# Regrouping the dt copy in DRAM, its store and its broadcast reload, with one semaphore per scan slot

A Trainium2 kernel in raw Bass, reviewed for correctness before it was run.

## The reference

~~~python
import numpy as np
import jax
import jax.numpy as jnp
def _softmax(x, axis=-1):
    return jax.nn.softmax(x, axis=axis)
def _gelu(x):
    return jax.nn.gelu(x, approximate=True)
def _silu(x):
    return jax.nn.silu(x)
def _sigmoid(x):
    return jax.nn.sigmoid(x)
def _layernorm(x, axis=-1, eps=1e-05):
    m = jnp.mean(x, axis=axis, keepdims=True)
    v = jnp.var(x, axis=axis, keepdims=True)
    return (x - m) / jnp.sqrt(v + eps)
def _scatter_add(tgt, idx, src, axis=0):
    return tgt.at[idx].add(src)
def _segment_sum(src, seg, n):
    return jax.ops.segment_sum(src, seg, n)
kernel_name = 'mk_hybrid_d1_jaxref_r4_f501b4'
def setup_inputs(seed: int=0):
    np.random.seed(seed)
    _w = jnp.asarray
    def _L0_attn_a_setup():
        import jax, jax.numpy as jnp
        import numpy as np
        D_MODEL = 256
        D_STATE = 16
        DT_RANK = 64
        DT_MIN = 0.001
        DT_MAX = 0.1
        key = jax.random.key(seed)
        ks = jax.random.split(key, 7)
        B, S = (2, 512)
        return {'x': jax.random.normal(ks[0], (B, S, D_MODEL), jnp.float32), 'w_in': jax.random.normal(ks[1], (D_MODEL, D_MODEL), jnp.float32) / np.sqrt(D_MODEL).astype(np.float32), 'w_x': jax.random.normal(ks[2], (D_MODEL, DT_RANK + 2 * D_STATE), jnp.float32) / np.sqrt(D_MODEL).astype(np.float32), 'w_dt': jax.random.normal(ks[3], (DT_RANK, D_MODEL), jnp.float32) / np.sqrt(DT_RANK).astype(np.float32), 'b_dt': jnp.zeros((D_MODEL,), jnp.float32), 'A_log': jax.random.normal(ks[5], (D_MODEL, D_STATE), jnp.float32) * 0.5, 'Dp': jax.random.normal(ks[6], (D_MODEL,), jnp.float32)}
    _L0_attn_a_in = _L0_attn_a_setup()
    def _L0_attn_b_setup():
        import jax, jax.numpy as jnp
        import numpy as np
        from jax import lax
        N_EMBD = 256
        N_HEAD = 16
        HEAD_DIM = N_EMBD // N_HEAD
        EPS = 1e-06
        B, T = (4, 512)
        def _feature_map(x):
            return jax.nn.elu(x) + 1.0
        key = jax.random.key(seed)
        ks = jax.random.split(key, 5)
        scale = 1.0 / np.sqrt(N_EMBD)
        return {'x': jax.random.normal(ks[0], (B, T, N_EMBD), jnp.float32), 'W_attn': jax.random.normal(ks[1], (N_EMBD, 3 * N_EMBD), jnp.float32) * scale, 'b_attn': jax.random.normal(ks[2], (3 * N_EMBD,), jnp.float32) * 0.01, 'W_proj': jax.random.normal(ks[3], (N_EMBD, N_EMBD), jnp.float32) * scale, 'b_proj': jax.random.normal(ks[4], (N_EMBD,), jnp.float32) * 0.01}
    _L0_attn_b_in = _L0_attn_b_setup()
    def _L0_ffn_setup():
        import jax, jax.numpy as jnp
        import numpy as np
        BLOCK = 16
        _GRID = jnp.array([0.0, 0.5, 1.0, 1.5, 2.0, 3.0, 4.0, 6.0], dtype=jnp.float32)
        _MID = jnp.array([0.25, 0.75, 1.25, 1.75, 2.5, 3.5, 5.0], dtype=jnp.float32)
        def fp4_quant_dequant(x):
            shape = x.shape
            xb = x.reshape(shape[:-1] + (shape[-1] // BLOCK, BLOCK))
            scale = jnp.max(jnp.abs(xb), axis=-1, keepdims=True) / 6.0
            scale = jnp.maximum(scale, jnp.float32(1e-12))
            xn = xb / scale
            idx = jnp.searchsorted(_MID, jnp.abs(xn))
            q = _GRID[idx] * jnp.sign(xn) * scale
            return q.reshape(shape)
        def fp4_linear(x, w):
            xq = fp4_quant_dequant(x)
            wq = fp4_quant_dequant(w)
            return jnp.einsum('bsk,nk->bsn', xq, wq)
        key = jax.random.key(seed)
        k1, k2, k3, k4 = jax.random.split(key, 4)
        H, I = (256, 704)
        x = jax.random.normal(k1, (4, 1024, H), dtype=jnp.float32)
        w_gate = jax.random.normal(k2, (I, H), dtype=jnp.float32) * 0.02
        w_up = jax.random.normal(k3, (I, H), dtype=jnp.float32) * 0.02
        w_down = jax.random.normal(k4, (H, I), dtype=jnp.float32) * 0.02
        return {'x': x, 'w_gate': w_gate, 'w_up': w_up, 'w_down': w_down}
    _L0_ffn_in = _L0_ffn_setup()
    _d = {'L0_attn_a_x': _L0_attn_a_in['x'], 'L0_attn_a_w_in': _L0_attn_a_in['w_in'], 'L0_attn_a_w_x': _L0_attn_a_in['w_x'], 'L0_attn_a_w_dt': _L0_attn_a_in['w_dt'], 'L0_attn_a_b_dt': _L0_attn_a_in['b_dt'], 'L0_attn_a_A_log': _L0_attn_a_in['A_log'], 'L0_attn_a_Dp': _L0_attn_a_in['Dp'], 'L0_attn_b_W_attn': _L0_attn_b_in['W_attn'], 'L0_attn_b_b_attn': _L0_attn_b_in['b_attn'], 'L0_attn_b_W_proj': _L0_attn_b_in['W_proj'], 'L0_attn_b_b_proj': _L0_attn_b_in['b_proj'], 'L0_ffn_w_gate': _L0_ffn_in['w_gate'], 'L0_ffn_w_up': _L0_ffn_in['w_up'], 'L0_ffn_w_down': _L0_ffn_in['w_down']}
    _x0 = _d['L0_attn_a_x']
    _d['L0_attn_a_x'] = jax.random.normal(jax.random.fold_in(jax.random.key(seed), 1), (16, 512, 256), dtype=_x0.dtype)
    del _x0
    return _d
def reference(L0_attn_a_x, L0_attn_a_w_in, L0_attn_a_w_x, L0_attn_a_w_dt, L0_attn_a_b_dt, L0_attn_a_A_log, L0_attn_a_Dp, L0_attn_b_W_attn, L0_attn_b_b_attn, L0_attn_b_W_proj, L0_attn_b_b_proj, L0_ffn_w_gate, L0_ffn_w_up, L0_ffn_w_down):
    def _L0_attn_a_ref(x, w_in, w_x, w_dt, b_dt, A_log, Dp):
        import jax, jax.numpy as jnp
        import numpy as np
        D_MODEL = 256
        D_STATE = 16
        DT_RANK = 64
        DT_MIN = 0.001
        DT_MAX = 0.1
        x_in = jnp.einsum('bsd,de->bse', x, w_in)
        proj = jnp.einsum('bsd,dp->bsp', x_in, w_x)
        dt_low, Bm, Cm = jnp.split(proj, [DT_RANK, DT_RANK + D_STATE], axis=-1)
        dt = jax.nn.softplus(jnp.einsum('bsr,rd->bsd', dt_low, w_dt) + b_dt) * (DT_MAX - DT_MIN) + DT_MIN
        A = -jnp.exp(A_log)
        b, s, d = x.shape
        h0 = jnp.zeros((b, d, D_STATE), x.dtype)
        dt_tm = jnp.swapaxes(dt, 0, 1)
        u_tm = jnp.swapaxes(x_in, 0, 1)
        B_tm = jnp.swapaxes(Bm, 0, 1)
        C_tm = jnp.swapaxes(Cm, 0, 1)
        def step(h, inp):
            dtt, ut, bt, ct = inp
            dA = dtt[:, :, None] * A
            barA = jnp.exp(dA)
            inp_term = jnp.einsum('bdn,bn,bd->bn', dA, bt, ut)
            h = barA * h + inp_term[:, None, :]
            y = jnp.einsum('bdn,bn->bd', h, ct) + Dp * ut
            return (h, y)
        _, ys = jax.lax.scan(step, h0, (dt_tm, u_tm, B_tm, C_tm))
        return jnp.swapaxes(ys, 0, 1)
    def _L0_attn_b_ref(x, W_attn, b_attn, W_proj, b_proj):
        import jax, jax.numpy as jnp
        import numpy as np
        from jax import lax
        N_EMBD = 256
        N_HEAD = 16
        HEAD_DIM = N_EMBD // N_HEAD
        EPS = 1e-06
        B, T = (4, 512)
        def _feature_map(x):
            return jax.nn.elu(x) + 1.0
        Bb, Tt, C = x.shape
        qkv = x @ W_attn + b_attn
        q, k, v = jnp.split(qkv, 3, axis=-1)
        def to_heads(t):
            return t.reshape(Bb, Tt, N_HEAD, HEAD_DIM).transpose(1, 0, 2, 3)
        q = _feature_map(to_heads(q))
        k = _feature_map(to_heads(k))
        v = to_heads(v)
        def step(carry, inp):
            kv, ksum = carry
            qt, kt, vt = inp
            kv = kv + kt[..., :, None] * vt[..., None, :]
            ksum = ksum + kt
            num = jnp.einsum('bhi,bhij->bhj', qt, kv)
            den = jnp.einsum('bhi,bhi->bh', qt, ksum)[..., None] + EPS
            return ((kv, ksum), num / den)
        init = (jnp.zeros((Bb, N_HEAD, HEAD_DIM, HEAD_DIM), x.dtype), jnp.zeros((Bb, N_HEAD, HEAD_DIM), x.dtype))
        _, y = lax.scan(step, init, (q, k, v))
        y = y.transpose(1, 0, 2, 3).reshape(Bb, Tt, C)
        return y @ W_proj + b_proj
    def _L0_ffn_ref(x, w_gate, w_up, w_down):
        import jax, jax.numpy as jnp
        import numpy as np
        BLOCK = 16
        _GRID = jnp.array([0.0, 0.5, 1.0, 1.5, 2.0, 3.0, 4.0, 6.0], dtype=jnp.float32)
        _MID = jnp.array([0.25, 0.75, 1.25, 1.75, 2.5, 3.5, 5.0], dtype=jnp.float32)
        def fp4_quant_dequant(x):
            shape = x.shape
            xb = x.reshape(shape[:-1] + (shape[-1] // BLOCK, BLOCK))
            scale = jnp.max(jnp.abs(xb), axis=-1, keepdims=True) / 6.0
            scale = jnp.maximum(scale, jnp.float32(1e-12))
            xn = xb / scale
            idx = jnp.searchsorted(_MID, jnp.abs(xn))
            q = _GRID[idx] * jnp.sign(xn) * scale
            return q.reshape(shape)
        def fp4_linear(x, w):
            xq = fp4_quant_dequant(x)
            wq = fp4_quant_dequant(w)
            return jnp.einsum('bsk,nk->bsn', xq, wq)
        gate = fp4_linear(x, w_gate)
        y = fp4_linear(x, w_up)
        h = jax.nn.silu(gate) * y
        return fp4_linear(h, w_down)
    x = L0_attn_a_x
    x = x + _L0_attn_a_ref(_layernorm(x, axis=-1), L0_attn_a_w_in, L0_attn_a_w_x, L0_attn_a_w_dt, L0_attn_a_b_dt, L0_attn_a_A_log, L0_attn_a_Dp)
    x = x + _L0_ffn_ref(_layernorm(x, axis=-1), L0_ffn_w_gate, L0_ffn_w_up, L0_ffn_w_down)
    x = x + _L0_attn_b_ref(_layernorm(x, axis=-1), L0_attn_b_W_attn, L0_attn_b_b_attn, L0_attn_b_W_proj, L0_attn_b_b_proj)
    x = x + _L0_ffn_ref(_layernorm(x, axis=-1), L0_ffn_w_gate, L0_ffn_w_up, L0_ffn_w_down)
    return x
_drawn_inputs = setup_inputs
def setup_inputs(seed=0):
    import zlib
    import numpy as np
    out = dict(_drawn_inputs(seed))
    spreads = {'L0_attn_a_b_dt': (0.0, 0.1)}
    factors = {'L0_attn_b_W_attn': 8.0,
     'L0_attn_b_b_attn': 8.0,
     'L0_attn_b_W_proj': 8.0,
     'L0_attn_b_b_proj': 8.0,
     'L0_ffn_w_gate': 8.0,
     'L0_ffn_w_up': 8.0,
     'L0_ffn_w_down': 8.0}
    for name, (base, spread) in spreads.items():
        noise = np.random.default_rng([zlib.crc32(name.encode()), seed]).standard_normal(out[name].shape)
        drawn = base * np.exp(spread * noise) if base else spread * noise
        out[name] = jnp.asarray(drawn.astype(out[name].dtype))
    for name, factor in factors.items():
        out[name] = (out[name] * factor).astype(out[name].dtype)
    return out
~~~

## The kernel before

This version passed the check below.

Parts that the change does not touch are left out, as marked.

~~~python
import math
from contextlib import ExitStack
import concourse.bass as bass
from concourse import mybir
ALU = mybir.AluOpType
ACT = mybir.ActivationFunctionType
AX = mybir.AxisListType
F32 = mybir.dt.float32
U32 = mybir.dt.uint32
BF16 = mybir.dt.bfloat16
P = 128
NB, T, D = 16, 512, 256
TILES = T // P
DH = D // P
NS, RANK = 16, 64
F = 704
SPLIT = ((0, 512), (512, F))
FK = -(-F // P)
FROWS, FTILES = 88, F // 88
QB = 16
HEADS, HD = 16, 16
HG = P // HD
VW = HD + 1
VP = 32
SETS = HEADS * VP // P
PARTS = 3
DT_MIN, DT_MAX = 0.001, 0.1
DT_SPAN = DT_MAX - DT_MIN
LN_EPS, DEN_EPS = 1e-5, 1e-6
BEATS = 2 * NS
SLOTS = 5
HALVES = NS * DH
N_SETUP_POOL = 34
PIECES = 8
TURNS = PIECES + 4
HEAD_BEAT = 1.0
HEAD = {
# ... lines 38 to 93 left out
PARTS_AT = {"P": (0, 0, 1), "M": (32, 1, 32), "Q": (33, 2, 16), "D": (32, 2, 16), "G": (32, 4, 8), "S": (48.95, 16, 2), "Y": (65.0, 1, 2), "R1": (66, 3, 4), "R2": (95.7, 7, 4)}
GAPS = {(0, 'G'): 0.248, (1, 'P'): -115.496, (0, 'Y'): 0.441, (1, 'G'): -0.078, (0, 'R1'): 0.017, (1, 'Y'): -1.677, (0, 'R2'): -0.036, (1, 'R1'): 0.006, (1, 'R2'): -0.011, (14, 'P'): -4.863, (14, 'G'): -0.008, (15, 'P'): 31.34, (14, 'Y'): 2.205, (15, 'G'): -0.061, (14, 'R1'): 0.057, (15, 'Y'): 2.0, (14, 'R2'): -0.034, (15, 'R1'): -0.105, (15, 'R2'): 0.382, (0, 'M'): 0.012, (0, 'S'): 8.461, (1, 'M'): 0.003, (1, 'S'): 0.388, (14, 'M'): -0.006, (14, 'S'): -0.172, (15, 'M'): -0.001, (15, 'S'): 0.629, (0, 'Q'): -0.047, (1, 'Q'): 0.047, (14, 'Q'): -0.064, (15, 'Q'): 0.032, (0, 'D'): 0.123, (1, 'D'): 0.152, (14, 'D'): -0.063, (15, 'D'): -0.136}
QUARTER = {
# ... lines 97 to 220 left out
SHIFT = {
# ... lines 222 to 427 left out
TIMES = {
# ... lines 429 to 481 left out
P_USES = {use: (use, "act", use) for use in ("xT0", "xT1", "u0", "u1", "low", "B")}
P_USES |= {"dt0": ("dt0", "act", "abs0"), "dt1": ("B", "act", "abs1"), "G": ("G", "dve", "inp")}
FFN_USES = {"xqT": ("turn_x", "act", "turn_x"), "gate0": ("up0", "dve", "gate0"), "up0": ("up0", "act", "copy_u0"),
            "both1": ("up1", "dve", "gate1"), "hqT0": ("turn_h", "act", "turn_h"),
            "hqT1": ("turn_h", "act", "turn_h"), "down": ("down", "dve", "down")}
ATTENTION_USES = {"xT": ("a_turn", "act", "a_turn"), "qk": ("a_qkv", "dve", "a_qkv"), "v": ("a_qkv", "act", "a_v"),
# ... lines 488 to 491 left out
USES = {"P": P_USES, "W": {"w": ("turn", "act", "keep")}, "Y": {"y": ("turn", "dve", "finish")}, "R1": {**FFN_USES, **ATTENTION_USES}, "R2": FFN_USES}
# ... lines 493 to 501 left out
def beats_of(engine):
    at = {(0, part, t, step): round(HEAD_BEAT * us, 6) for us, part, t, step in HEAD[engine]}
    for b in range(NB):
        for part, step in TIMES[engine]:
            if b or part != "P":
# ... lines 507 to 509 left out
AT = {engine: beats_of(engine) for engine in TIMES}
ORDER = {engine: sorted(AT[engine], key=lambda z: (AT[engine][z], z[0], z[2])) for engine in TIMES}
class Banks:
    def __init__(self, count):
        free, seen, self.nth = [0.0] * count, [0] * count, {}
        for b, part, t, step in ORDER["pe"]:
            for use, (made, engine, drained) in USES.get(part, {}).items():
                if made == step and not (use == "kv" and t == TILES - 1):
                    j = min(range(count), key=lambda n: (free[n], n))
                    free[j] = max(AT["pe"][b, part, t, step], AT[engine][b, part, t, drained])
                    seen[j] += 1
                    self.nth[part, t, use, b] = (j, seen[j])
    def bank_of(self, part, b, t, use):
        return self.nth[part, t, use, b][0]
    def at(self, part, b, t, use):
        return self.nth[part, t, use, b]
EXPONENT = 0x7F800000
ROUNDER = 1.5 * 2.0**22
ROUNDER_PER = 2.0**23 / 2.1
TIES_DOWN = 1.0 + 2.0**-23
UNTIE = 1.0 - 2.0**-22
class Chain:
# ... lines 532 to 536 left out
    def after(self, eng):
        if self.n:
            eng.wait_ge(self.sem, self.n)
def upto(batch, per, nth, inc=1):
    return (batch * per + nth + 1) * inc
def rows_of(m):
    h, i = divmod(m, NS)
    return h, 4 * (i % 4) + i // 4
def build(nc, x_d, w_in_d, w_x_d, w_dt_d, b_dt_d, alog_d, dp_d, wa_d, ba_d, wp_d, bp_d, wg_d, wu_d, wd_d, out_d):
    ctx = ExitStack()
    with ctx:
        def sb(name, shape, dt=F32):
            return ctx.enter_context(nc.sbuf_tensor(name, shape, dt))
        def bank(name):
            return ctx.enter_context(nc.psum_tensor(name, [P, 512], F32))
        def sem(name):
            return ctx.enter_context(nc.semaphore(name))
# ... lines 554 to 559 left out
        warm = sb("warm", [P, 1])
        euler = sb("euler", [P, DH, NS])
        minus_half = sb("minus_half", [P, TILES])
        w_in = sb("w_in", [P, DH, D])
        w_x = sb("w_x", [P, DH, P])
        w_dt = sb("w_dt", [P, D])
        b_dt = sb("b_dt", [P, DH])
        a_neg = sb("a_neg", [P, DH, NS])
        a_rows = sb("a_rows", [P, DH, NS])
        rows_e = sb("rows_e", [P, DH, NS])
        a_rep = sb("a_rep", [P, DH, P])
        sel_bc = sb("sel_bc", [P, 2, P])
# ... lines 572 to 588 left out
        sp_pos = [sb(f"sp_pos{h}", [P, T]) for h in range(DH)]
        dt = sb("dt", [P, DH, T])
        du = p_xn[:, :, :].rearrange("p c d -> p (c d)").rearrange("p (h t) -> p h t", h=DH)
        sp_exp, sp_inv = (p_xT[:, 0, :], du[:, 0, :]), (p_xT[:, 1, :], du[:, 1, :])
        b_rep = sb("b_rep", [P, T])
        scan_bufs = sb("scan_bufs", [P, SLOTS, DH, T])
        bar = [scan_bufs[:, i, :, :] for i in range(SLOTS)]
        x1 = sb("x1", [P, TILES, D])
        x3 = [sb(f"x3_{i}", [P, TILES, D]) for i in range(2)]
# ... lines 598 to 623 left out
        class Ffn:
            def __init__(self, name, part):
# ... lines 626 to 636 left out
                self.hqT = sb(f"{name}_hqT", [P, FK, P])
                self.tanh = [sb(f"{name}_tanh{i}", [P, hi - lo]) for i, (lo, hi) in enumerate(SPLIT)]
                self.x_normed, self.x_scaled, self.x_rounded, self.x_quant = (
                    sem(f"{name}_x_{n}") for n in ("normed", "scaled", "rounded", "quant"))
                self.h_made, self.h_scaled, self.h_rounded, self.h_quant = (
                    sem(f"{name}_h_{n}") for n in ("made", "scaled", "rounded", "quant"))
                self.tanh_ready = sem(f"{name}_tanh_ready")
                self.x_lean, self.h_lean = sb(f"{name}_x_lean", [P, D]), sb(f"{name}_h_lean", [P, F])
                self.x_leaned, self.h_leaned = sem(f"{name}_x_leaned"), sem(f"{name}_h_leaned")
                self.x_max_ready, self.x_scale_ready = sem(f"{name}_x_max_ready"), sem(f"{name}_x_scale_ready")
                self.h_max_ready, self.h_scale_ready = sem(f"{name}_h_max_ready"), sem(f"{name}_h_scale_ready")
                self.up_copied, self.multiplied = sem(f"{name}_up_copied"), sem(f"{name}_multiplied")
        acc_y, c_rep, inp = bank("acc_y"), bank("c_bank"), bank("inp_bank")
        banks = [bank(f"bank{j}") for j in range(5)]
        filled = [sem(f"bank{j}_filled") for j in range(len(banks))]
        drained = [sem(f"bank{j}_drained") for j in range(len(banks))]
        uses = Banks(len(banks))
        f1, f2 = Ffn("f1", "R1"), Ffn("f2", "R2")
        an = Norm("an")
        s_w, s_attn, s_bias = sem("s_weights"), sem("s_attn"), sem("s_bias")
        s_raw = [sem(f"s_raw_{n}") for n in "gud"]
        bias_split, rep_ready, a_neg_ready = sem("bias_split"), sem("rep_ready"), sem("a_neg_ready")
        w_max_ready, w_scale_ready, w_inv_ready, w_scaled, w_abs_ready = (
            sem(f"w_{n}") for n in ("max_ready", "scale_ready", "inv_ready", "scaled", "abs_ready"))
        w_leaned, w_rounded, w_made = (sem(f"w_{n}") for n in ("leaned", "rounded", "made"))
        s_rows, rows_ready = sem("s_rows"), sem("rows_ready")
        s_set, s_tables = sem("s_setup_pool"), sem("s_tables")
        s_w_chain = sem("s_weight_steps")
        x_loaded = sem("x_loaded")
        p_var_ready, p_rstd_ready, p_below_ready = (sem(f"p_{n}_ready") for n in ("var", "rstd", "below"))
        p_normed = sem("p_normed")
        p_abs_ready, p_exp_ready, p_ln_ready = ([sem(f"p_{n}_ready{h}") for h in range(DH)] for n in ("abs", "exp", "ln"))
        p_dt_ready, p_du_ready = sem("p_dt_ready"), sem("p_du_ready")
        p_st_ready, p_mv_ready = sem("p_st_ready"), sem("p_mv_ready")
        p_soft_ready = sem("p_soft_ready")
        p_log_ready = [sem(f"p_log_ready{h}") for h in range(DH)]
        den_ready, rden_ready, kv_fresh = sem("den_ready"), sem("rden_ready"), sem("kv_fresh")
        scans_done, bar_ready = sem("scans_done"), sem("bar_ready")
        dt_kept = [sem(f"dt_kept{h}") for h in range(DH)]
        dt_spread = [[sem(f"dt_spread{i}_{h}") for h in range(DH)] for i in range(SLOTS)]
        root_ready, a_root_ready = sem("root_ready"), sem("a_root_ready")
        read_out, summed, c_ready = sem("read_out"), sem("summed"), sem("c_ready")
        skip_ready = sem("skip_ready")
        a_exp_ready, qk_ready = sem("a_exp_ready"), sem("qk_ready")
        kv_ready = sem("kv_ready")
        s_masked, select_allowed = sem("s_masked"), sem("select_allowed")
        dma_allowed, aggr_allowed = sem("dma_allowed"), sem("aggr_allowed")
        x4_stored = [sem(f"x4_stored{t}") for t in range(TILES)]
        def blocks(ap, width):
            return ap.rearrange("p (a b) -> p a b", b=QB), width // QB
        def flat(qk):
            return qk[:, :, :, :].rearrange("p a g n -> p (a g n)")
        def spread(scale, width):
            return scale.unsqueeze(2).broadcast_to([scale.shape[0], width // QB, QB])
        def wait_filled(eng, part, b, t, use):
            j, n = uses.at(part, b, t, use)
            eng.wait_ge(filled[j], n)
            return banks[j], drained[j]
        def wait_drained(eng, part, b, t, use):
            j, n = uses.at(part, b, t, use)
            eng.wait_ge(drained[j], n)
        def first(b, t=0):
            return b == 0 and t <= 0
        def steps_of(engine):
            for b, part, t, step in ORDER[engine]:
                yield b, b % 2, part, t, step
        def slot_of(b, k):
            nth, slot = divmod(b * NS + k, SLOTS)
            return slot, nth
        dt_copy = nc.dram_tensor("dt_copy", (NB, DH, P, T), F32, kind="Internal").ap()
        block = ctx.enter_context(nc.Block())
        g_raw, u_raw = (masked[:, i, :, :].rearrange("p h t -> p (h t)") for i in range(2))
        x1_flat = x1[:, :, :].rearrange("p c d -> p (c d)")
        n_first = 6
        def piece(i):
            if i >= PIECES:
                return f1.h[i - PIECES]
            half = (g_raw, u_raw)[i // 4]
            return half[0:FROWS, (i % 4) * 2 * D:(i % 4 + 1) * 2 * D]
        def small(i):
            rows, n = (FROWS, 2 * D // QB) if i < PIECES else (P, F // QB)
            at = 64 * i if i < PIECES else 64 * PIECES + 88 * (i - PIECES)
            return x1_flat[0:rows, at:at + n], x1_flat[0:rows, at + n:at + 2 * n]
        def scratch(i):
            f = (f1, f2)[i % 2]
            rows, n = (FROWS, 2 * D) if i < PIECES else (P, F)
            return f.h_abs[0:rows, 0:n], f.h_lean[0:rows, 0:n]
        @block.sync
        def _(sp):
            sp.dma_start(xp[0][:, :, :], x_v[0]).then_inc(x_loaded, 16)
            for dst, src in (
                (w_in[:, :, :], w_in_d.rearrange("(k p) e -> p k e", p=P)),
                (w_x[:, :, 0:RANK + 2 * NS], w_x_d.rearrange("(k p) e -> p k e", p=P)),
                (w_dt[0:RANK, :], w_dt_d),
                (b_dt[:, :], b_dt_d.rearrange("(h p) -> p h", p=P)),
                (a_neg[:, :, :], alog_d.rearrange("(h p) n -> p h n", p=P)),
                (dp[:, :], dp_d.rearrange("(h p) -> p h", p=P)),
            ):
                sp.dma_start(dst, src, allow_slow_non_contiguous=True).then_inc(s_w, 16)
            for raw, src, n in ((g_raw, wg_d, 0), (u_raw, wu_d, 1)):
                sp.dma_start(raw[0:FROWS, :].rearrange("p (a k) -> p a k", k=D),
                             src.rearrange("(a p) k -> p a k", p=FROWS)).then_inc(s_raw[n], 16)
            for h in range(DH):
                sp.dma_start(f1.h[h], wd_d[h * P:(h + 1) * P, :]).then_inc(s_raw[2], 16)
            for dst, src in (
                *((b_qk[32 * i:32 * i + 2 * DH, :], ba_d[0:2 * D].rearrange("(g n) -> g n", n=P))
                  for i in range(PARTS)),
                (b_v[:, :], ba_d[2 * D:3 * D].rearrange("(a n) -> a n", a=1).broadcast_to([P, D])),
                (b_proj[:, :], bp_d.rearrange("(a n) -> a n", a=1).broadcast_to([P, D])),
            ):
                sp.dma_start(dst, src, allow_slow_non_contiguous=True).then_inc(s_bias, 16)
            for state in range(NS):
                sp.dma_start(a_rows[8 * state:8 * state + 8, :, :],
                             alog_d[:, state].rearrange("(h n d) -> d h n", h=DH, n=NS),
                             allow_slow_non_contiguous=True).then_inc(s_rows, 16)
            sp.dma_start(w_proj[:, :, :], wp_d.rearrange("(k p) e -> p k e", p=P)).then_inc(s_attn, 16)
            sp.dma_start(w_attn[:, :, :], wa_d.rearrange("(k p) e -> p k e", p=P)).then_inc(s_attn, 16)
            sp.wait_ge(x_loaded, 16)
            sp.dma_start(xp[1][:, :, :], x_v[1]).then_inc(x_loaded, 16)
            def load(b, par):
                if b >= 2:
                    sp.wait_ge(x_loaded, upto(b - 1, 1, 0, 16))
                    sp.sem_inc(dma_allowed, 1)
                    for j in range(2):
                        wait_drained(sp, "Y", b - 2, j, "y")
                        sp.sem_inc(dma_allowed, 1)
                    sp.dma_start(xp[par][:, :, :], x_v[b]).then_inc(x_loaded, 16)
            def keep_dt(b, h):
                sp.wait_ge(p_dt_ready, upto(b, DH, h))
                sp.sem_inc(dma_allowed, 1)
                sp.dma_start(dt_copy[b, h], dt[:, h, :]).then_inc(dt_kept[h], 16)
            def spread_dt(b, k):
                slot, nth = slot_of(b, k)
                if k % (NS // DH) == 0:
                    sp.wait_ge(dt_kept[k // (NS // DH)], upto(b, 1, 0, 16))
                    sp.sem_inc(dma_allowed, 1)
                if nth:
                    sp.wait_ge(summed, (b * NS + k - SLOTS) // DH + 1)
                    sp.sem_inc(dma_allowed, 1)
                for h in range(DH):
                    if nth:
                        sp.wait_ge(dt_spread[slot][h], 16 * nth)
                        sp.sem_inc(dma_allowed, 1)
                    c, rows = rows_of(DH * k + h)
                    lo = 8 * rows
                    sp.dma_start(bar[slot][:, h, :], dt_copy[b, c, lo:lo + 8, :].unsqueeze(0).broadcast_to([NS, 8, T]))\
                        .then_inc(dt_spread[slot][h], 16)
            def store(b, par, t):
                wait_drained(sp, "R2", b, t, "down")
                sp.sem_inc(dma_allowed, 1)
                if not first(b):
                    sp.wait_ge(x4_stored[t], upto(b - 1, 1, 0, 16))
                    sp.sem_inc(dma_allowed, 1)
                sp.dma_start(out_v[b, :, t, :], x3[par][:, t, :]).then_inc(x4_stored[t], 16)
            for b, q, part, t, step in steps_of("sp"):
                if step == "load":
                    load(b, q)
                elif step in ("keep0", "keep1"):
                    keep_dt(b, int(step[-1]))
                elif step == "spread":
                    spread_dt(b, t)
                else:
                    store(b, q, t)
            for t in range(TILES):
                sp.wait_ge(x4_stored[t], 16 * NB)
        @block.gpsimd
        def _(pool):
            done = [0]
            def setup(instruction):
                done[0] += 1
                instruction.then_inc(s_set, 1)
            for c, v in ((ident, 0.0), (one_col, 1.0), (minus_one, -1.0), (eps_col, LN_EPS), (minus_half, -0.5),
                         (half_span, -0.5 * DT_SPAN)):
                setup(pool.memset(c[:, :], v))
            setup(pool.memset(sel_y[:, :, :], 0.0))
            for f in (f1, f2):
                for wide in f.h_wide:
                    setup(pool.memset(wide[:, F:FK * P], 0.0))
            pool.wait_ge(s_set, done[0])
            setup(pool.memset(w_dn[F - (FK - 1) * P:P, FK - 1, :], 0.0))
# ... lines 817 to 820 left out
            for k in range(DH):
                setup(pool.memset(w_x[:, k, RANK + 2 * NS:P], 0.0))
            setup(pool.memset(rows_e[:, :, :], math.e))
            setup(pool.memset(euler[:, :, :], math.e))
# ... lines 825 to 848 left out
            def half_decay_rates():
                pool.wait_ge(s_rows, 16 * NS)
                pool.tensor_tensor(a_rows[:, :, :], rows_e[:, :, :], a_rows[:, :, :], ALU.pow).then_inc(rows_ready, 1)
                pool.wait_ge(rows_ready, 1)
                pool.tensor_tensor(a_rows[:, :, :], a_rows[:, :, :],
                                   half_span[:, :].unsqueeze(2).broadcast_to([P, DH, NS]), ALU.mult)\
                    .then_inc(rows_ready, 1)
            def rstd(norm, b, t):
# ... lines 857 to 867 left out
            def weights(i, s):
# ... lines 869 to 872 left out
                by = inv if s == "norm" else scale
                pool.tensor_tensor(v, v, by.unsqueeze(2).broadcast_to([by.shape[0], by.shape[1], QB]), ALU.mult)\
                    .then_inc(signal, 1)
            def times(f, b, t, src, scale, dst, width, ready, signal):
# ... lines 877 to 893 left out
            def attention(b, t, s):
                r = t % 2
                for g in range(2 * int(s[-1]), 2 * int(s[-1]) + 2):
                    wait_drained(pool, "R1", b, t, f"S{g}")
                    pool.sem_inc(select_allowed, 1)
                    pool.affine_select(out=sm[r][:, 4 * g:4 * g + 4, :], in_=sm[r][:, 4 * g:4 * g + 4, :],
                                       compare_op=ALU.is_ge, fill=0.0, base=0, pattern=[[0, 4], [1, P]],
                                       channel_multiplier=-1)\
                        .then_inc(s_masked, 1)
            def part_p(b, par, s):
                if s == "rstd":
                    pool.wait_ge(p_mv_ready, upto(b, 1, 0))
                    pool.tensor_tensor(p_var[:, :], p_mv[:, :, 1], eps_col[:, :].broadcast_to([P, TILES]), ALU.add)\
                        .then_inc(p_var_ready, 1)
                    pool.tensor_tensor(p_below[:, :], p_mv[:, :, 0], minus_one[:, :].broadcast_to([P, TILES]), ALU.mult)
                    pool.wait_ge(p_var_ready, upto(b, 1, 0))
                    pool.tensor_tensor(p_rstd[:, :], p_var[:, :], minus_half[:, :], ALU.pow).then_inc(p_rstd_ready, 1)
                    pool.wait_ge(p_rstd_ready, upto(b, 1, 0))
                    pool.tensor_tensor(p_below[:, :], p_below[:, :], p_rstd[:, :], ALU.mult).then_inc(p_below_ready, 1)
                elif step in ("log0", "log1"):
                    h = int(step[-1])
                    wait_drained(pool, "P", b, 0, f"dt{h}")
                    pool.wait_ge(p_ln_ready[h], upto(b, 1, 0))
                    pool.tensor_tensor(sp_pos[h][:, :], sp_pos[h][:, :], dt[:, h, :], ALU.add)\
                        .then_inc(p_log_ready[h], 1)
                else:
                    pool.wait_ge(p_dt_ready, upto(b, DH, DH - 1))
                    pool.tensor_tensor(du[:, :, :], dt[:, :, :], u[par][:, :, :], ALU.mult)\
                        .then_inc(p_du_ready, 1)
            for b, q, part, t, step in steps_of("pool"):
# ... lines 924 to 939 left out
                else:
                    ffn(f1 if part == "R1" else f2, b, t, step)
        @block.scalar
        def _(act):
            def weights(i, step):
                if step == "abs":
                    act.wait_ge(w_scaled, i + 1)
                    if i >= 2:
                        act.wait_ge(w_rounded, i - 1)
                    nc.scalar.activation(scratch(i)[0], piece(i), ACT.Abs, scale=ROUNDER_PER).then_inc(w_abs_ready, 1)
                elif i < PIECES:
                    src, done = wait_filled(act, "W", 0, i, "w")
                    a = 2 * (i % 4) * FROWS
                    nc.scalar.activation(w_gu[:, :, i // 4, a:a + 2 * FROWS],
                                         src[:, 0:4 * FROWS].rearrange("p (k n) -> p k n", k=DH), ACT.Copy)\
                        .then_inc(done, 1)
                else:
                    src, done = wait_filled(act, "W", 0, i, "w")
                    h, late = divmod(i - PIECES, 2)
                    k = 4 * late
                    n = FK - 1 - k if late else 4
                    last = nc.scalar.activation(w_dn[:, k:k + n, h * P:(h + 1) * P],
                                                src[:, 0:n * P].rearrange("p (k n) -> p k n", k=n), ACT.Copy)
                    if late:
                        rows = F - (FK - 1) * P
                        last = nc.scalar.activation(w_dn[0:rows, FK - 1, h * P:(h + 1) * P],
                                                    src[0:rows, n * P:(n + 1) * P], ACT.Copy)
                    last.then_inc(done, 1)
            def decay(b, m):
                n, h = divmod(m, DH)
                if first(b, m):
                    act.wait_ge(rows_ready, 2)
                slot, nth = slot_of(b, n)
                act.wait_ge(dt_spread[slot][h], 16 * (nth + 1))
                (c, at), half = rows_of(m), bar[slot][:, h, :]
                nc.scalar.activation(half, half, ACT.Exp, scale=a_rows[:, c, at:at + 1]).then_inc(root_ready, 1)
            def square(b, n):
                both = bar[slot_of(b, n)[0]].rearrange("p h t -> p (h t)")
                act.wait_ge(root_ready, upto(b, HALVES, DH * n + 1))
                nc.scalar.activation(both, both, ACT.Square).then_inc(bar_ready, 1)
            def part_p(b, par, step):
                def evac(use, dst, rows=P):
                    src, done = wait_filled(act, "P", b, 0, use)
                    nc.scalar.activation(dst, src[0:rows, :], ACT.Copy).then_inc(done, 1)
                if step == "norm":
                    act.wait_ge(x_loaded, upto(b, 1, 0, 16))
                    act.wait_ge(p_below_ready, upto(b, 1, 0))
                    if not first(b):
                        wait_drained(act, "P", b - 1, 0, "G")
                    for c in range(TILES):
                        last = nc.scalar.activation(p_xn[:, c, :], xp[par][:, c, :], ACT.Identity,
                                                    bias=p_below[:, c:c + 1], scale=p_rstd[:, c:c + 1])
                    last.then_inc(p_normed, 1)
                elif step in ("xT0", "xT1"):
                    evac(step, p_xT[:, int(step[-1]), :])
                elif step in ("u0", "u1"):
                    if b >= 2:
                        wait_drained(act, "Y", b - 2, 1, "y")
                    evac(step, u[par][:, int(step[-1]), :])
                elif step == "low":
                    evac(step, low[:, :])
                elif step == "B":
                    if not first(b):
                        wait_drained(act, "P", b - 1, 0, "G")
                    evac(step, b_rep[:, :])
                elif step in ("abs0", "abs1"):
                    h = int(step[-1])
                    if first(b) and h == 0:
                        act.wait_ge(s_w, 16 * n_first)
                    src, done = wait_filled(act, "P", b, 0, f"dt{h}")
                    if not first(b):
                        act.wait_ge(dt_kept[h], upto(b - 1, 1, 0, 16))
                        act.wait_ge(p_du_ready, upto(b - 1, 1, 0))
                    nc.scalar.activation(dt[:, h, :], src[:, :], ACT.Abs, bias=b_dt[:, h:h + 1])\
                        .then_inc(p_abs_ready[h], 1)
                    nc.scalar.activation(sp_pos[h][:, :], src[:, :], ACT.Relu, bias=b_dt[:, h:h + 1])\
                        .then_inc(done, 1)
                elif step in ("log0", "log1"):
                    h = int(step[-1])
                    act.wait_ge(p_exp_ready[h], upto(b, 8, 3))
                    nc.scalar.activation(dt[:, h, :], sp_exp[h], ACT.Ln, bias=one_col[:, :])\
                        .then_inc(p_ln_ready[h], 1)
                elif step in ("exp0", "exp1"):
                    h = int(step[-1])
                    act.wait_ge(p_abs_ready[h], upto(b, 1, 0))
                    nc.scalar.activation(sp_exp[h], dt[:, h, :], ACT.Exp, scale=-0.125).then_inc(p_exp_ready[h], 1)
                elif step in ("inv0", "inv1"):
                    h = int(step[-1])
                    act.wait_ge(p_ln_ready[h], upto(b, 1, 0))
                    nc.scalar.activation(sp_inv[h], dt[:, h, :], ACT.Exp, scale=-0.125).then_inc(p_exp_ready[h], 1)
                else:
                    n, h = int(step[2]), int(step[3])
# ... lines 1032 to 1041 left out
            def ffn(f, b, par, t, s):
# ... lines 1043 to 1064 left out
                elif s in ("up0", "up1"):
                    half = int(s[-1])
                    lo, hi = SPLIT[half]
                    use = "both1" if half else "gate0"
                    src, _ = wait_filled(act, f.part, b, t, use)
                    if not first(b, t):
                        wait_drained(act, f.part, b if t else b - 1, (t - 1) % TILES, use)
                    nc.scalar.activation(f.tanh[half][:, :], src[:, 0:hi - lo], ACT.Tanh, scale=0.5)\
                        .then_inc(f.tanh_ready, 1)
                elif s == "copy_u0":
# ... lines 1075 to 1078 left out
                elif s == "copy_u1":
                    lo, hi = SPLIT[1]
                    src, _ = wait_filled(act, f.part, b, t, "both1")
                    if not first(b, t):
                        act.wait_ge(f.h_rounded, upto(b, TILES, t - 1))
                    nc.scalar.activation(f.h_lean[:, lo:hi], src[:, hi - lo:2 * (hi - lo)], ACT.Copy)\
                        .then_inc(f.up_copied, 1)
                elif s == "turn_h":
# ... lines 1087 to 1145 left out
        def _(pe):
            pe.wait_ge(s_set, N_SETUP_POOL)
            def turn_weights(i):
# ... lines 1149 to 1156 left out
                else:
                    h, late = divmod(i - PIECES, 2)
                    pe.wait_ge(w_made, PIECES + h + 1)
                    to, done = take("W", 0, i, "w")
# ... lines 1161 to 1223 left out
            def sum_states(b, g):
                pe.wait_ge(read_out, upto(b, NS // DH, g, 2 * DH))
                if g == NS // DH // 2:
                    pe.wait_ge(skip_ready, upto(b, DH, 0))
                elif g == 0 and not first(b):
                    pe.wait_ge(skip_ready, upto(b - 1, DH, 1))
                for m in range(2 * DH * g, 2 * DH * (g + 1)):
                    slot, _ = slot_of(b, m // DH)
                    j, q = divmod(rows_of(m)[1], 4)
                    last = nc.tensor.matmul(acc_y[32 * j:32 * j + 32, :], sel_y[:, q, :], bar[slot][:, m % DH, :],
                                            start=(q == 0), stop=(q == 3), tile_position=(0, 32 * j),
                                            skip_group_check=True)
# ... lines 1236 to 1245 left out
            def ffn(f, b, t, s):
# ... lines 1247 to 1254 left out
                elif s in ("up0", "up1"):
                    half = int(s[-1])
                    lo, hi = SPLIT[half]
                    if f is f1 and first(b, t) and half == 0:
                        for i in range(TURNS):
                            wait_drained(pe, "W", 0, i, "w")
                    for g, use in enumerate(("both1",) if half else ("gate0", "up0")):
                        to, done = take(f.part, b, t, use, ["xqT"])
                        for k in range(DH):
                            if half:
                                last = nc.tensor.matmul(to[:, 0:2 * (hi - lo)], f.xqT[:, k, :], w_gu[:, k, :, lo:hi],
                                                        start=(k == 0), stop=(k == DH - 1))
                            else:
                                last = nc.tensor.matmul(to[:, :], f.xqT[:, k, :], w_gu[:, k, g, lo:hi],
                                                        start=(k == 0), stop=(k == DH - 1))
                        last.then_inc(done, 1)
                elif s == "turn_h":
                    pe.wait_ge(f.h_quant, upto(b, TILES, t))
                    for part in range(2):
                        to, filled = take(f.part, b, t, f"hqT{part}")
                        for k in range(3):
                            lo = (3 * part + k) * P
                            last = nc.tensor.transpose(to[:, k * P:(k + 1) * P], f.h_wide[r][:, lo:lo + P],
                                                       ident[:, :])
                        last.then_inc(filled, 1)
# ... lines 1280 to 1285 left out
            def attention(b, t, s):
# ... lines 1287 to 1313 left out
                elif s == "a_s0":
                    pe.wait_ge(qk_ready, upto(b, TILES, t))
                    taken = [take("R1", b, t, f"S{g}") for g in range(4)]
                    for grp in range(DH):
                        for odd in range(2):
                            at = (2 * grp + odd) * P
                            for g, (to, filled) in enumerate(taken):
                                rows = slice(2 * HD * g, 2 * HD * (g + 1))
                                last = nc.tensor.matmul(to[:, at:at + P], fqk[r][rows, 1, grp, :],
                                                        q_par[r][rows, odd, grp, :], start=True, stop=True)
                                if grp == DH - 1 and odd:
                                    last.then_inc(filled, 1)
# ... lines 1326 to 1331 left out
                elif s == "a_sum":
# ... lines 1333 to 1339 left out
                    if t:
                        for st in range(SETS):
                            grp, lo = divmod(4 * st, HG)
                            nc.tensor.matmul(to[:, st * P:(st + 1) * P],
                                             kv[:, grp, lo:lo + 4, :].rearrange("p h j -> p (h j)"),
                                             fqk[r][:, 0, grp, :], start=(st == 0), stop=False,
                                             skip_group_check=True)
# ... lines 1347 to 1395 left out
        def _(dve):
            dve.wait_ge(s_set, N_SETUP_POOL)
            def tables():
                for i in range(2):
                    lo = RANK + i * NS
                    nc.vector.tensor_copy(sel_bc[:, i, :].rearrange("p (s d) -> p s d", s=NS),
                                          ident[:, lo:lo + NS].unsqueeze(2).broadcast_to([P, NS, 8]))
                for q in range(4):
                    nc.vector.tensor_reduce(sel_y[:, q, 8 * q:8 * q + 8], ident[:, :].rearrange("p (s d) -> p d s", s=NS),
                                            AX.X, ALU.add)
                by_parity = headmask[:, :, 0].rearrange("p (a e) -> p e a", e=2)
                nc.vector.tensor_reduce(evenodd[:, :], by_parity, AX.X, ALU.add).then_inc(s_tables, 1)
            def input_rates():
                dve.wait_ge(a_neg_ready, 1)
                for k in range(DH):
                    last = nc.vector.tensor_scalar(a_rep[:, k, :].rearrange("p (s d) -> p s d", s=NS),
                                                   a_neg[:, k, :].unsqueeze(2).broadcast_to([P, NS, 8]), -DT_SPAN, None,
                                                   ALU.mult)
# ... lines 1414 to 1428 left out
            w_chain = Chain(s_w_chain)
            def split(whole, parts, rows):
                for i in range(PARTS):
                    w_chain.after(dve)
# ... lines 1433 to 1509 left out
            def scan(b, par, m):
                n, h = divmod(m, DH)
                half = bar[slot_of(b, n)[0]][:, h, :]
                if m == 0:
                    wait_drained(dve, "P", b, 0, "G")
                dve.wait_ge(bar_ready, upto(b, NS, n))
                nc.vector.tensor_tensor_scan(half, half, inp[:, :], 0.0, ALU.mult, ALU.add)\
                    .then_inc(scans_done, 1)
# ... lines 1518 to 1524 left out
            def skip_term(b, par, h):
                dve.wait_ge(summed, upto(b, NS // DH, NS // DH // 2 * (h + 1) - 1))
                nc.vector.scalar_tensor_tensor(u[par][:, h, :], u[par][:, h, :], dp[:, h:h + 1], acc_y[:, :],
                                               ALU.mult, ALU.add).then_inc(skip_ready, 1)
# ... lines 1529 to 1664 left out
_INS = ["L0_attn_a_x", "L0_attn_a_w_in", "L0_attn_a_w_x", "L0_attn_a_w_dt", "L0_attn_a_b_dt", "L0_attn_a_A_log",
        "L0_attn_a_Dp", "L0_attn_b_W_attn", "L0_attn_b_b_attn", "L0_attn_b_W_proj", "L0_attn_b_b_proj",
        "L0_ffn_w_gate", "L0_ffn_w_up", "L0_ffn_w_down"]
def kernel(**inputs):
# ... lines 1669 to 1673 left out
    for name in _INS:
        a = np.ascontiguousarray(inputs[name])
        arrays[name] = a
        args.append(nc.dram_tensor(name, a.shape, mybir.dt.from_np(a.dtype), kind="ExternalInput").ap())
    args.append(nc.dram_tensor("out", (NB, T, D), F32, kind="ExternalOutput").ap())
# ... lines 1679 to 1682 left out
~~~

## The change

The change halves the number of broadcast DMAs that fill the scan buffers. `dt` is stored to `dt_copy` in an order that puts the two 8-row groups of one slot side by side, so a single DMA with 4 KiB rows fills both halves of `bar[slot]`. The store becomes four 32-partition DMAs per half, and `dt_spread` shrinks to one semaphore per slot. Everything after the reload is meant to see the same data as before.

~~~diff
--- before.py
+++ after.py
@@ -672,9 +672,9 @@
         p_log_ready = [sem(f"p_log_ready{h}") for h in range(DH)]
         den_ready, rden_ready, kv_fresh = sem("den_ready"), sem("rden_ready"), sem("kv_fresh")
         scans_done, bar_ready = sem("scans_done"), sem("bar_ready")
         dt_kept = [sem(f"dt_kept{h}") for h in range(DH)]
-        dt_spread = [[sem(f"dt_spread{i}_{h}") for h in range(DH)] for i in range(SLOTS)]
+        dt_spread = [sem(f"dt_spread{i}") for i in range(SLOTS)]
         root_ready, a_root_ready = sem("root_ready"), sem("a_root_ready")
         read_out, summed, c_ready = sem("read_out"), sem("summed"), sem("c_ready")
         skip_ready = sem("skip_ready")
         a_exp_ready, qk_ready = sem("a_exp_ready"), sem("qk_ready")
@@ -702,9 +702,9 @@
                 yield b, b % 2, part, t, step
         def slot_of(b, k):
             nth, slot = divmod(b * NS + k, SLOTS)
             return slot, nth
-        dt_copy = nc.dram_tensor("dt_copy", (NB, DH, P, T), F32, kind="Internal").ap()
+        dt_copy = nc.dram_tensor("dt_copy", (NB, DH, NS // DH, 8, DH * T), F32, kind="Internal").ap()
         block = ctx.enter_context(nc.Block())
         g_raw, u_raw = (masked[:, i, :, :].rearrange("p h t -> p (h t)") for i in range(2))
         x1_flat = x1[:, :, :].rearrange("p c d -> p (c d)")
         n_first = 6
@@ -763,25 +763,26 @@
                     sp.dma_start(xp[par][:, :, :], x_v[b]).then_inc(x_loaded, 16)
             def keep_dt(b, h):
                 sp.wait_ge(p_dt_ready, upto(b, DH, h))
                 sp.sem_inc(dma_allowed, 1)
-                sp.dma_start(dt_copy[b, h], dt[:, h, :]).then_inc(dt_kept[h], 16)
+                for j in range(4):
+                    to = dt_copy[b, h].rearrange("(q i) e (s t) -> q i e s t", i=2, s=DH)
+                    sp.dma_start(to[:, j // 2, :, j % 2, :], dt[32 * j:32 * j + 32, h, :]).then_inc(dt_kept[h], 16)
             def spread_dt(b, k):
                 slot, nth = slot_of(b, k)
                 if k % (NS // DH) == 0:
-                    sp.wait_ge(dt_kept[k // (NS // DH)], upto(b, 1, 0, 16))
+                    sp.wait_ge(dt_kept[k // (NS // DH)], upto(b, 1, 0, 4 * 16))
                     sp.sem_inc(dma_allowed, 1)
                 if nth:
                     sp.wait_ge(summed, (b * NS + k - SLOTS) // DH + 1)
                     sp.sem_inc(dma_allowed, 1)
-                for h in range(DH):
-                    if nth:
-                        sp.wait_ge(dt_spread[slot][h], 16 * nth)
-                        sp.sem_inc(dma_allowed, 1)
-                    c, rows = rows_of(DH * k + h)
-                    lo = 8 * rows
-                    sp.dma_start(bar[slot][:, h, :], dt_copy[b, c, lo:lo + 8, :].unsqueeze(0).broadcast_to([NS, 8, T]))\
-                        .then_inc(dt_spread[slot][h], 16)
+                if nth:
+                    sp.wait_ge(dt_spread[slot], 16 * nth)
+                    sp.sem_inc(dma_allowed, 1)
+                c, pair = divmod(k, NS // DH)
+                sp.dma_start(bar[slot].rearrange("p h t -> p (h t)"),
+                             dt_copy[b, c, pair].unsqueeze(0).broadcast_to([NS, 8, DH * T]))\
+                    .then_inc(dt_spread[slot], 16)
             def store(b, par, t):
                 wait_drained(sp, "R2", b, t, "down")
                 sp.sem_inc(dma_allowed, 1)
                 if not first(b):
@@ -969,9 +970,9 @@
                 n, h = divmod(m, DH)
                 if first(b, m):
                     act.wait_ge(rows_ready, 2)
                 slot, nth = slot_of(b, n)
-                act.wait_ge(dt_spread[slot][h], 16 * (nth + 1))
+                act.wait_ge(dt_spread[slot], 16 * (nth + 1))
                 (c, at), half = rows_of(m), bar[slot][:, h, :]
                 nc.scalar.activation(half, half, ACT.Exp, scale=a_rows[:, c, at:at + 1]).then_inc(root_ready, 1)
             def square(b, n):
                 both = bar[slot_of(b, n)[0]].rearrange("p h t -> p (h t)")
~~~

## The check

The check is the build for the chip, then a run in the instruction-level simulator with its race detector on. The run must end, and the outputs must be finite and agree with the reference within bounds. The ways it can end:

A. it passes
B. a data race: two accesses to the same memory (SBUF, PSUM or DRAM) that nothing orders, a PSUM bank conflict among them
C. a semaphore race: a wait that different increments can meet, or an increment or clear that is not ordered with a wait and can change what the wait sees
D. deadlock or hang: instructions wait on each other for ever, whether the build finds the cycle, the simulator stops, or the run times out
E. NaN or inf turns up in an output or on the way
F. wrong values: finite, but they differ from the reference by more than the check allows
G. a read of memory that was never written or still holds another tile's data, or an access out of bounds
H. the build refuses the kernel: no space, an operand or instruction that the hardware rules do not allow, or a check of the builder such as low-precision accumulation
I. the chip stops the program with an error

## The review, before the run

**Layout.** The old source row was `lo = 8 * rows_of(2k+h)`. With `pair = k % 8` this is 64·(pair%2) + 32·h + 8·(pair//2). The new store sends partition 32j + 8q + e to pair 2q + j//2, row e, half j%2. Substituting gives partition 64·(pair%2) + 32·s + 8·(pair//2) + e, which is the same mapping. The four values of j cover all 8 pairs and both halves, so no byte of `dt_copy[b, h]` stays unwritten. `a_rows[:, c, at]` is still indexed by `rows_of(m)` and stays consistent.

**Shapes.** The reload writes [128, 1024] from [16, 8, 1024]. The earlier version already paired [128, 512] with [16, 8, 512]. The store pairs [4, 8, 512] in DRAM with [32, 512] in SBUF. The counts match, the innermost run is contiguous, and the SBUF side keeps its partitions in dim 0.

**`dt_spread`.** Each slot use has one DMA of +16. `spread_dt` waits for `16 * nth`, and `decay` waits for `16 * (nth + 1)` for either half. The old contents are protected by the unchanged `summed` wait. This is safe.

**`dt_kept`.** Each `keep_dt(b, h)` now adds 4·16 = 64 where it used to add 16. There are two consumers.

- `spread_dt` was updated: `upto(b, 1, 0, 4 * 16)` is 64(b+1), the total through batch b.
- ACT's `abs0`/`abs1` steps were not. They still run `act.wait_ge(dt_kept[h], upto(b - 1, 1, 0, 16))`, which is 16b. This wait lets ACT overwrite `dt[:, h, :]` after the previous batch's store has read it.

At b = 1 the wait is for 16, while batch 0 posts four increments of 16 from DMAs issued with no wait between them. Any one of them, or a mix of partial completions, can meet it. The Trainium skill's "DMA: Bandwidth & Descriptors" page says that DMAs of one issuing queue do not complete in FIFO order and that an intermediate count does not identify the bytes that landed. From b = 2 on, 16b ≤ 64(b−1), so older batches already satisfy the wait and it orders nothing.

**Can another path supply the order?** `p_du_ready` covers only GpSimd's read of `dt`. The drained `G` bank before `norm` also follows from `du`, not from the store. One path is SP's 64(b+1) wait, then the reload DMA, then `dt_spread`, then `decay` on ACT.

- For half 0 this path needs `decay(b-1, 0)` before `abs0(b)` in ACT's order. That is plausible in steady state.
- For half 1, SP waits on `dt_kept[1]` only at k = 8, so this path needs `decay(b-1, 16)` before `abs1(b)` in ACT's order. That is mid-batch and doubtful.
- For batch 1, P may run before the decays of batch 0 that this path needs. The path then vanishes.

There is a second effect. If `keep_dt(1, 1)` stands before `spread_dt(0, 8)` on SP, batch 1's increments are no longer ordered after all of batch 0's. The wait for 64 could then be met by a mixture.

In practice the stores probably finish long before the overwrite, so values would likely be right. The race detector checks order, not luck. SP waits on `x_loaded`, `x4_stored` and `dt_spread` before it reuses each for another DMA. That suggests the kernel depends on unambiguous partial counts.

**Least trusted place:** the unchanged `dt_kept` wait in ACT's `abs0`/`abs1`. The wait precedes the write it guards, so an ambiguous semaphore should be reported before the data race on `dt`. A detector that treats same-queue DMAs as ordered would report the data race instead.

**Other failures.** No wait exceeds its total, so a hang is unlikely. Arithmetic is unchanged. SBUF use is the same and five semaphores are freed.

Chances: A 17%, B 27%, C 49%, D 1%, E 1%, F 2%, G 1%, H 2%, I 0%.

Forecast: C

## The result

The version failed with a semaphore race.

~~~text
SemaphoreRace: Activation (I-6158) waits for semaphore $212 dt_kept1 >= 16, which can be met by SP (I-99) (incremented it to 16) and also by SP (I-102) (incremented it to 64): on hardware the wait may pass after either.
~~~

## The repair

A later version passed the same check. Against the failing version:

~~~diff
--- before.py
+++ after.py
@@ -1003,19 +1003,19 @@
                     if not first(b):
                         wait_drained(act, "P", b - 1, 0, "G")
                     evac(step, b_rep[:, :])
                 elif step in ("abs0", "abs1"):
                     h = int(step[-1])
                     if first(b) and h == 0:
                         act.wait_ge(s_w, 16 * n_first)
                     src, done = wait_filled(act, "P", b, 0, f"dt{h}")
                     if not first(b):
-                        act.wait_ge(dt_kept[h], upto(b - 1, 1, 0, 16))
+                        act.wait_ge(dt_kept[h], upto(b - 1, 1, 0, 4 * 16))
                         act.wait_ge(p_du_ready, upto(b - 1, 1, 0))
                     nc.scalar.activation(dt[:, h, :], src[:, :], ACT.Abs, bias=b_dt[:, h:h + 1])\
                         .then_inc(p_abs_ready[h], 1)
                     nc.scalar.activation(sp_pos[h][:, :], src[:, :], ACT.Relu, bias=b_dt[:, h:h + 1])\
                         .then_inc(done, 1)
                 elif step in ("log0", "log1"):
                     h = int(step[-1])
                     act.wait_ge(p_exp_ready[h], upto(b, 8, 3))
                     nc.scalar.activation(dt[:, h, :], sp_exp[h], ACT.Ln, bias=one_col[:, :])\
~~~

## Why

**The fault.** Each `keep_dt(b, h)` used to issue one DMA, so `dt_kept[h]` rose by 16 per batch. The change puts the store in `for j in range(4):`, and every DMA in it ends in `.then_inc(dt_kept[h], 16)`. The semaphore now rises by 64 per batch and half.

Two places in the printed code wait on it. `spread_dt` was rescaled to `upto(b, 1, 0, 4 * 16)`. ACT's `abs0`/`abs1` step kept `act.wait_ge(dt_kept[h], upto(b - 1, 1, 0, 16))`.

**The message.** It names `dt_kept1 >= 16`, so h = 1. The threshold is `upto(b - 1, 1, 0, 16)` = 16·((b − 1)·1 + 0 + 1) = 16b, so b = 1. The wait stands before batch 1's `ACT.Abs` into `dt[:, 1, :]`, and it should hold that write until batch 0's store has read the tile.

SP I-99 brings the count to 16 and SP I-102 brings it to 64. Four steps of 16, on four consecutive instruction numbers, fit the four stores of `keep_dt(0, 1)`. No wait stands between those stores. A threshold of 16 lies at the first quarter of that set, so the wait by itself does not show that the other stores of the set have read `dt[:, 1, :]`. In the earlier version one store made up the whole 16, so the same threshold was exact.

For later batches the stale wait is weaker still. At b = 2 it asks for 32, and batch 0 alone supplies 64. In general 16b ≤ 64(b − 1) for b ≥ 2, so the wait no longer covers the preceding batch at all.

**The repair.** One line changes: the threshold becomes `upto(b - 1, 1, 0, 4 * 16)` = 64b. At b = 1 that is 64, the full total of batch 0's four stores, so no proper subset of them can meet it. Batch 1's own stores should not be able to help: `keep_dt` first waits for `p_dt_ready` of its batch and half, and that value of `dt` is computed from the `abs` step behind this very wait. The line that signals `p_dt_ready` is among those left out, so this last link rests on the names and the data flow.

The repair therefore cures the fault. It restores the order between all four reads of `dt[:, h, :]` and the next overwrite, for every batch. The other lines in its hunk are context.

The new DRAM layout, the wide reload, the single `dt_spread[slot]` per slot and the rescaled wait in `spread_dt` are all unchanged in the version that passed. None of them was the fault.

**Not settled.** The message names `dt_kept1` and says nothing of `dt_kept0`, although both waits had the same stale threshold. One reading is that for half 0 the chain SP wait for 64, reload, `decay` on ACT already came before `abs0` of batch 1. The step tables that would show this are left out. Whether the data race on `dt` would have been reported had the semaphore race not stopped the run is also not shown.

## On a chip

It could do harm on a chip where nothing else orders the two: ACT could overwrite `dt` while a store still has to read it, and `dt_copy` would then hold another batch's values. By the Trainium skill's page "DMA: Bandwidth & Descriptors", only the full count proves that data has landed, and an HWDGE copy that uses k engines posts 16 − k at once; if the store's patterns reach the queue as written (slowest dims 4 and 32, so k = 4), two issued stores post 24 without waiting for any data. No chip run is shown.

## The review in hindsight

The review chose the right letter and the right line. What decided it was listing every consumer of `dt_kept` after the increment went from 16 to 64: "`spread_dt` was updated", and the ACT steps "were not". It then worked out b = 1 as a wait for 16 against four increments of 16. It also singled out half 1 as the half with the weaker alternative order, and the message names `dt_kept1`.

One sentence has nothing under it: "In practice the stores probably finish long before the overwrite, so values would likely be right." No step times were counted for it. The store's slowest dims, 4 in DRAM and 32 in SBUF, could have been put through the engine-count rule, which suggests that the stale wait may pass without waiting for any data.

## What to carry to other kernels

When one DMA is split into several on the same semaphore, list every wait on that semaphore, on every engine, and rescale each one. The wait that guards reuse of the source buffer often sits on a different engine from the wait that consumes the data. Where the count only rises, a threshold left at the old scale does not itself hang; it can pass early, and in later trips the increments of older trips can already meet it. A wait below the total of DMAs in flight together does not say which of them has finished.
